# Finer and uneven gather segments, a data-driven wait for the last groups, and a ninth gather slot carved from idle buffers

A Trainium2 kernel in raw Bass, reviewed for correctness before it was run.

## The reference

~~~python
import numpy as np
import jax
import jax.numpy as jnp
def _softmax(x, axis=-1):
    return jax.nn.softmax(x, axis=axis)
def _gelu(x):
    return jax.nn.gelu(x, approximate=True)
def _silu(x):
    return jax.nn.silu(x)
def _sigmoid(x):
    return jax.nn.sigmoid(x)
def _layernorm(x, axis=-1, eps=1e-05):
    m = jnp.mean(x, axis=axis, keepdims=True)
    v = jnp.var(x, axis=axis, keepdims=True)
    return (x - m) / jnp.sqrt(v + eps)
def _scatter_add(tgt, idx, src, axis=0):
    return tgt.at[idx].add(src)
def _segment_sum(src, seg, n):
    return jax.ops.segment_sum(src, seg, n)
kernel_name = 'mk_adj_ffn_d1_adj_r2_b0073f'
def setup_inputs(seed: int=0):
    np.random.seed(seed)
    _w = jnp.asarray
    def _rec_inputs():
        import jax
        import jax.numpy as jnp
        _gk = jax.random.key(seed)
        x = -0.0002928 + 1 * jax.random.normal(jax.random.fold_in(_gk, 1), (128, 128, 128), jnp.float32)
        _a = jax.random.bernoulli(jax.random.fold_in(_gk, 2), 0.0625, (128, 128, 128))
        _a = jnp.logical_or(_a, jnp.swapaxes(_a, -1, -2))
        _a = jnp.logical_or(_a, jnp.eye(128, dtype=bool))
        _af = _a.astype(jnp.float32)
        _af = _af * jax.random.uniform(jax.random.fold_in(_gk, 3), (128, 128, 128), jnp.float32, 0.05, 1)
        adj = _af
        return (x, adj)
    x, adj = _rec_inputs()
    def _L0_gnn_setup():
        import jax, jax.numpy as jnp
        import numpy as np
        B, N, D, H = (8, 1024, 128, 512)
        RMS_EPS = 1e-06
        def _rmsnorm(h, w, eps=RMS_EPS):
            var = jnp.mean(jnp.square(h), axis=-1, keepdims=True)
            return h * jax.lax.rsqrt(var + eps) * w
        key = jax.random.key(seed)
        ks = jax.random.split(key, 5)
        x = jax.random.normal(ks[0], (B, N, D), dtype=jnp.float32)
        adjacency = jax.random.uniform(ks[1], (B, N, N), dtype=jnp.float32)
        epsilon = jnp.zeros((), dtype=jnp.float32)
        W1 = jax.random.normal(ks[2], (D, H), dtype=jnp.float32) * (1.0 / np.sqrt(D))
        b1 = jnp.zeros((H,), dtype=jnp.float32)
        rms_weight = jnp.ones((H,), dtype=jnp.float32)
        W2 = jax.random.normal(ks[3], (H, D), dtype=jnp.float32) * (1.0 / np.sqrt(H))
        b2 = jnp.zeros((D,), dtype=jnp.float32)
        return {'x': x, 'adjacency': adjacency, 'epsilon': epsilon, 'W1': W1, 'b1': b1, 'rms_weight': rms_weight, 'W2': W2, 'b2': b2}
    _L0_gnn_all = _L0_gnn_setup()
    _L0_gnn_in = {k: v for k, v in _L0_gnn_all.items() if k in ('epsilon', 'W1', 'b1', 'rms_weight', 'W2', 'b2')}
    del _L0_gnn_all
    def _L0_ffn_setup():
        import jax, jax.numpy as jnp
        import numpy as np
        B, S, H, F, E, K = (8, 2048, 128, 256, 16, 2)
        EPS = 1e-05
        key = jax.random.key(seed)
        ks = jax.random.split(key, 9)
        sc = 0.02
        return {'x': jax.random.normal(ks[0], (B, S, H), dtype=jnp.float32), 'gate_w': jax.random.normal(ks[1], (H, E), dtype=jnp.float32) * sc, 'gate_b': jnp.zeros((E,), dtype=jnp.float32), 'w1': jax.random.normal(ks[2], (E, H, F), dtype=jnp.float32) * sc, 'b1': jnp.zeros((E, F), dtype=jnp.float32), 'w2': jax.random.normal(ks[3], (E, F, H), dtype=jnp.float32) * sc, 'b2': jnp.zeros((E, H), dtype=jnp.float32), 'gamma': jnp.ones((H,), dtype=jnp.float32), 'beta': jnp.zeros((H,), dtype=jnp.float32)}
    _L0_ffn_all = _L0_ffn_setup()
    _L0_ffn_in = {k: v for k, v in _L0_ffn_all.items() if k in ('gate_w', 'gate_b', 'w1', 'b1', 'w2', 'b2', 'gamma', 'beta')}
    del _L0_ffn_all
    return {'x': x, 'adj': adj, 'L0_gnn_epsilon': _L0_gnn_in['epsilon'], 'L0_gnn_W1': _L0_gnn_in['W1'], 'L0_gnn_b1': _L0_gnn_in['b1'], 'L0_gnn_rms_weight': _L0_gnn_in['rms_weight'], 'L0_gnn_W2': _L0_gnn_in['W2'], 'L0_gnn_b2': _L0_gnn_in['b2'], 'L0_ffn_gate_w': _L0_ffn_in['gate_w'], 'L0_ffn_gate_b': _L0_ffn_in['gate_b'], 'L0_ffn_w1': _L0_ffn_in['w1'], 'L0_ffn_b1': _L0_ffn_in['b1'], 'L0_ffn_w2': _L0_ffn_in['w2'], 'L0_ffn_b2': _L0_ffn_in['b2'], 'L0_ffn_gamma': _L0_ffn_in['gamma'], 'L0_ffn_beta': _L0_ffn_in['beta']}
def reference(x, adj, L0_gnn_epsilon, L0_gnn_W1, L0_gnn_b1, L0_gnn_rms_weight, L0_gnn_W2, L0_gnn_b2, L0_ffn_gate_w, L0_ffn_gate_b, L0_ffn_w1, L0_ffn_b1, L0_ffn_w2, L0_ffn_b2, L0_ffn_gamma, L0_ffn_beta):
    import jax
    import jax.numpy as jnp
    def _L0_gnn_ref(x, adjacency, epsilon, W1, b1, rms_weight, W2, b2):
        import jax, jax.numpy as jnp
        import numpy as np
        B, N, D, H = (8, 1024, 128, 512)
        RMS_EPS = 1e-06
        def _rmsnorm(h, w, eps=RMS_EPS):
            var = jnp.mean(jnp.square(h), axis=-1, keepdims=True)
            return h * jax.lax.rsqrt(var + eps) * w
        neighbor_sum = jnp.einsum('bnm,bmd->bnd', adjacency, x)
        agg = epsilon * x + neighbor_sum
        h = jnp.einsum('bnd,dh->bnh', agg, W1) + b1
        h = jax.nn.silu(_rmsnorm(h, rms_weight))
        out = jnp.einsum('bnh,hd->bnd', h, W2) + b2
        return out
    def _L0_ffn_ref(x, gate_w, gate_b, w1, b1, w2, b2, gamma, beta):
        import jax, jax.numpy as jnp
        import numpy as np
        B, S, H, F, E, K = (8, 2048, 128, 256, 16, 2)
        EPS = 1e-05
        gate_logits = x @ gate_w + gate_b
        topk_vals, topk_idx = jax.lax.top_k(gate_logits, K)
        topk_w = jax.nn.softmax(topk_vals, axis=-1)
        h = jax.nn.relu(jnp.einsum('bsh,ehf->bsef', x, w1) + b1)
        expert_out = jnp.einsum('bsef,efh->bseh', h, w2) + b2
        sel = jnp.take_along_axis(expert_out, topk_idx[:, :, :, None], axis=2)
        moe = jnp.sum(topk_w[..., None] * sel, axis=2)
        y = x + moe
        mu = jnp.mean(y, axis=-1, keepdims=True)
        var = jnp.var(y, axis=-1, keepdims=True)
        return (y - mu) / jnp.sqrt(var + EPS) * gamma + beta
    x = x + _L0_gnn_ref(_layernorm(x, axis=-1), adj, L0_gnn_epsilon, L0_gnn_W1, L0_gnn_b1, L0_gnn_rms_weight, L0_gnn_W2, L0_gnn_b2)
    x = x + _L0_ffn_ref(_layernorm(x, axis=-1), L0_ffn_gate_w, L0_ffn_gate_b, L0_ffn_w1, L0_ffn_b1, L0_ffn_w2, L0_ffn_b2, L0_ffn_gamma, L0_ffn_beta)
    return x
_drawn_inputs = setup_inputs
def setup_inputs(seed=0):
    import zlib
    import numpy as np
    out = dict(_drawn_inputs(seed))
    spreads = {'L0_gnn_b1': (0.0, 0.302),
     'L0_gnn_rms_weight': (1.0, 0.2),
     'L0_gnn_b2': (0.0, 0.1),
     'L0_ffn_gate_b': (0.0, 0.268),
     'L0_ffn_b1': (0.0, 0.8),
     'L0_ffn_b2': (0.0, 0.281),
     'L0_ffn_gamma': (1.0, 0.2),
     'L0_ffn_beta': (0.0, 0.1)}
    factors = {'L0_ffn_w1': 3.958, 'L0_ffn_w2': 3.116}
    for name, (base, spread) in spreads.items():
        noise = np.random.default_rng([zlib.crc32(name.encode()), seed]).standard_normal(out[name].shape)
        drawn = base * np.exp(spread * noise) if base else spread * noise
        out[name] = jnp.asarray(drawn.astype(out[name].dtype))
    for name, factor in factors.items():
        out[name] = (out[name] * factor).astype(out[name].dtype)
    return out
~~~

## The kernel before

This version passed the check below.

Parts that the change does not touch are left out, as marked.

~~~python
import concourse.bass as bass
from concourse import mybir
from contextlib import ExitStack
P = 128
NB = 128
GB = 4
NG = NB // GB
D = 128
H = 512
HC = H // P
E = 16
TOPK = 2
F = 256
FC = F // P
TOK = NB * P
ROW = D + 4
TILE = 256
TH = TILE // P
CAP = TOK + TILE
RING = 3
RING2 = 6
NT = TOK * TOPK // TILE + E - 1
CAP_T = CAP // TILE
FIRST = 6
CUTS = tuple(range(4, 26, 3))
FULL_AT = 29
SEGS = CUTS + (FULL_AT,)
NS = len(SEGS) + 2
LAG = 2
MIX_FROM = FIRST + TOPK * P * GB * SEGS[0] // TILE + E - 1 + LAG
MIXED = (NT - MIX_FROM) // GB
RINGM = 8
BLANK = 11
PG = 4
ROOM_M = 6
NQ = NS * E
WROW = F + FC * D + FC
LN_EPS = 1e-5
RMS_EPS = 1e-6
def gnn_moe(nc, x, adj_t, eps, w1, b1, rms_w, w2, b2, gate_w, gate_b, w_exp, b2_exp, gamma, beta, out):
    fp32, bf16, i32, u32 = mybir.dt.float32, mybir.dt.bfloat16, mybir.dt.int32, mybir.dt.uint32
    ALU, ACT, AX = mybir.AluOpType, mybir.ActivationFunctionType, mybir.AxisListType
    dispatched = nc.dram_tensor("dispatched", [(E + 1) * CAP, ROW], fp32, kind="Internal").ap()
    results = nc.dram_tensor("results", [NT * TILE, D], fp32, kind="Internal").ap()
    r_row = nc.dram_tensor("r_row", [RING, GB, P], fp32, kind="Internal").ap()
    b2_split = nc.dram_tensor("b2_split", [3, E * D], bf16, kind="Internal").ap()
    ctx = ExitStack()
    with ctx:
        def sb(name, shape, dt=fp32):
            return ctx.enter_context(nc.sbuf_tensor(name, shape, dt))
        def sem(name):
            return ctx.enter_context(nc.semaphore(name))
# ... lines 53 to 105 left out
        top_i = sb("top_i", [P, GB, 8], u32)
        hot = sb("hot", [P, GB, TOPK, E])
        cnt = sb("cnt", [P, RING, GB, E], bf16)
        carry = sb("carry", [P, RING, GB, E], bf16)
        slot_e = sb("slot_e", [P, GB, E])
        slot_m = sb("slot_m", [P, GB, TOPK, E])
        slot_f = sb("slot_f", [P, GB * TOPK])
        slot_i = sb("slot_i", [P, RING, GB * TOPK], i32)
        slots = sb("slots", [P, NG, GB * TOPK])
        place = sb("place", [P, NG, GB * TOPK], i32)
        above_i = sb("above_i", [P, E], i32)
        above = sb("above", [P, E])
        closer = sb("closer", [P, E])
        nearer = sb("nearer", [P, PG * GB * TOPK])
        t_n = sb("t_n", [P, 2, 2, E])
        tot = sb("tot", [P, E])
        hist = sb("hist", [P, NS - 2, GB, E], bf16)
        nt_i = sb("nt_i", [P, 2, NS, E], i32)
        nt_f = sb("nt_f", [P, NS - 1, E])
        upto_t = sb("upto_t", [P, NS + 1, E])
        run = sb("run", [P, 2, NS, E // 2 + E])
        sum_t = sb("sum_t", [P, NS])
        end_t = sb("end_t", [P, NS, E])
        jump = sb("jump", [P, 2, NS, E])
        cap_t = sb("cap_t", [P, NS, E])
        fill = sb("fill", [P, 2 * E])
        iota_ef = sb("iota_ef", [P, E])
        f_m = sb("f_m", [1, 2, FIRST, E])
        f_s = sb("f_s", [1, 2, FIRST])
        f_r = sb("f_r", [1, FIRST])
        first_table = sb("first_table", [1, FIRST, 2], i32)
        need = sb("need", [1, NS - 2], i32)
        run2 = sb("run2", [P, 2, 3 * E])
        pick = sb("pick", [P, 2 * E])
        room = work[:, :, :, :].rearrange("p a b c -> p (a b c)")
        t_m = sb("t_m", [P, 2, 2, NQ])
        t_s = sb("t_s", [P, 2, 2])
        t_r = sb("t_r", [P, 2])
        t_c = sb("t_c", [P, 3, 2])
        table = sb("table", [1, NT + RING2, 3], i32)
        pad_row = sb("pad_row", [1, E], i32)
        pad = sb("pad", [P, TH, ROW])
        tin = sb("tin", [P, RING2, TH, ROW])
        wts = sb("wts", [P, RING2, WROW])
        tut = sb("tut", [P, 2, TILE])
        hid = sb("hid", [P, 2, FC, TILE])
        gate = sb("gate", [P, 2, TH])
        tout = sb("tout", [P, RING2, TH, D])
        moe = sb("moe", [P, (RINGM - ROOM_M) * GB * TOPK * D])
        n3 = adj_sb
        blank = moe[:, 0:BLANK * D].rearrange("p (a d) -> p a d", d=D)
        results_by_part = results.rearrange("(p a) d -> p a d", p=P)
        g3 = xn
        o3 = agg[:].rearrange("p k (j d) -> p k j d", d=D)
        bank = [ctx.enter_context(nc.psum_tensor(f"bank{k}", [P, 512], fp32)) for k in range(8)]
        h_ps, agg_ps, out_ps, q_ps, misc_ps = bank[0:4], bank[4], bank[5], bank[6], bank[7]
        tut_ps, hid_ps, exp_ps = bank[0:2], bank[2:4], bank[4:6]
        w1_in = sem("w1_in")
        eps_in = sem("eps_in")
        mid_in = sem("mid_in")
# ... lines 166 to 168 left out
        ini2 = sem("ini2")
        made2 = sem("made2")
        gw2_made = sem("gw2_made")
        gram_tr = sem("gram_tr")
# ... lines 173 to 260 left out
        def count(i, n, per=1, each=RING):
            return per * n if i is None else i * (per * each) + per * n
        def has(i, g, n=NG):
            return i is not None or 0 <= g < n
        def pipeline(eng, step, first, lead, turns, last, each=RING):
            for t in range(first, lead):
                step(None, t)
            with eng.Fori(0, turns) as i:
                for k in range(each):
                    step(i, lead + k)
            for t in range(lead + turns * each, last):
                step(None, t)
        P1 = (-7, 7, (NG - 7 - 7) // RING, NG + 3)
        P2 = (-1, 7, (NB - 2) // RING2, NT + 1)
        def moe_of(g):
            k = g % RINGM
            part, k = (room, k) if k < ROOM_M else (moe, k - ROOM_M)
            n = GB * TOPK * D
            return part[:, k * n:(k + 1) * n].rearrange("p (j c d) -> p j c d", j=GB, c=TOPK)
        def tiles_and_groups(eng, tile_step, post_step, tail_step):
            pipeline(eng, tile_step, -1, 7, NG // RING2, MIX_FROM, RING2)
            for t in range(MIX_FROM, NT + 1):
                tile_step(None, t)
                turn, quarter = divmod(t - MIX_FROM, GB)
                if turn < MIXED:
                    post_step(turn, (quarter,))
            for turn in range(MIXED, NG - 1):
                post_step(turn)
            tail_step()
        N_MADE = 6
        N_MADE2 = 14
        def pad_rows(r):
            return dispatched[bass.ds(r, TILE), :].rearrange("(p a) w -> p a w", a=TH)
        block = ctx.enter_context(nc.Block())
        @block.sync
        def _(sp):
            sp.dma_start(w1_sb[:], w1).then_inc(w1_in, 16)
            sp.dma_start(b1_sb[:], b1).then_inc(w1_in, 16)
            def step(i, t):
                g = t + 7
                if has(i, g):
# ... lines 302 to 304 left out
                    b = count(i, g, GB)
                    sp.dma_start(xs[:, bass.ds(b, GB), :], x[:, bass.ds(b, GB), :]).then_inc(x_in[k], 16)
                g = t + 5
                if has(i, g):
                    k = g % RING
                    if g >= RING:
                        sp.wait_ge(agg_done, count(i, g - RING + 1))
                    sp.dma_start(adj_sb[:, k], adj_t[:, bass.ds(count(i, g, GB), GB), :]).then_inc(adj_in[k], 16)
                g = t + 1
                if has(i, g):
# ... lines 315 to 322 left out
                if i is None and t == 0:
                    sp.wait_ge(made2, N_MADE2)
                if has(i, t, NT * TILE // P // BLANK):
                    sp.dma_start(results_by_part[:, bass.ds(count(i, t, BLANK), BLANK), :], blank).then_inc(zeroed, 16)
            pipeline(sp, step, *P1)
            sp.wait_ge(b2_cut, 1)
            sp.dma_start(b2_split.rearrange("k (e d) -> e k d", d=D), b2e_part[:]).then_inc(b2_moved, 16)
            sp.wait_ge(b2_moved, 16)
            sp.dma_start(b2e[:], b2_split).then_inc(b2_in, 16)
            sp.wait_ge(made2, N_MADE2)
            sp.dma_start(pad_rows(E * CAP), pad[:]).then_inc(padded, 16)
            def tile_step(i, t, entries=table):
# ... lines 335 to 337 left out
                if loads or keeps:
                    k = n % RING2
                    lo, hi = 0 if loads else 2, 3 if keeps else 2
                    _, got = nc.values_load_multi_w_load_instructions(
                        entries[0:1, bass.ds(at, 1), lo:hi].rearrange("p t q -> p (t q)"),
                        engines=[mybir.EngineType.SP], min_val=0, max_val=E * CAP,
                        skip_runtime_bounds_check_because="the table holds rows of the tile list alone")
                    if keeps:
                        sp.wait_ge(t_out, count(i, n - RING2 + 1, 1, RING2))
                        d = nc.s_assert_within(got[-1], 0, (NT - 1) * TILE,
                                               skip_runtime_bounds_check_because="tiles lie densely there")
                        sp.dma_start(results[bass.ds(d, TILE), :].rearrange("(a p) d -> p a d", p=P), tout[:, k])\
                            .then_inc(t_kept[k], 16)
                    if loads:
                        r = nc.s_assert_within(got[0], 0, E * CAP,
                                                skip_runtime_bounds_check_because="clamped in the tile list")
                        w = nc.s_assert_within(got[1], 0, (E - 1) * P,
                                                skip_runtime_bounds_check_because="clamped in the tile list")
                        sp.dma_start(tin[:, k], dispatched[bass.ds(r, TILE), :].rearrange("(a p) w -> p a w", p=P))\
                            .then_inc(tin_in[k], 16)
                        sp.dma_start(wts[:, k], w_exp[bass.ds(w, P), :]).then_inc(wts_in[k], 16)
            sp.wait_ge(first_done, 1)
            for k in range(RING):
                sp.wait_ge(scattered[k], 16 * GB * TOPK * len(range(k, FULL_AT, RING)))
            for n in range(RING2):
                tile_step(None, n - 4, entries=first_table)
            sp.wait_ge(pad_done, 1)
            _, starts = nc.values_load_multi_w_load_instructions(
                pad_row[0:1, 0:E // 2], engines=[mybir.EngineType.SP], min_val=0, max_val=E * CAP)
            for r in starts:
                sp.dma_start(pad_rows(r), pad[:]).then_inc(padded, 16)
            for n in range(RING2, FIRST):
                tile_step(None, n - 4, entries=first_table)
            sp.wait_ge(padded, 16 * (E + 1))
            sp.wait_ge(zeroed, NT * TILE // P // BLANK * 16)
            sp.wait_ge(table_done, 1)
            sp.wait_ge(kept_done, 1)
            for k in range(RING):
                sp.wait_ge(scattered[k], 16 * GB * TOPK * len(range(k, NG, RING)))
            def store(g):
                if 0 <= g < NG:
                    sp.wait_ge(p_o, g + 1)
                    sp.dma_start(out[:, g * GB:(g + 1) * GB, :], o3[:, g % RING]).then_inc(stored[g % RING], 16)
            lead = RING2 + 1
            turns = (MIX_FROM - lead) // RING2
            pipeline(sp, tile_step, FIRST - 4, lead, turns, MIX_FROM, RING2)
            for t in range(MIX_FROM, NT + RING2 - 4):
                tile_step(None, t)
                turn, quarter = divmod(t - MIX_FROM, GB)
                if quarter == 3 and turn < MIXED:
                    store(turn - 3)
            for g in range(MIXED - 3, NG):
                store(g)
            for k in range(RING):
                sp.wait_ge(stored[k], 16 * len(range(k, NG, RING)))
        @block.gpsimd
        def _(pool):
            nc.gpsimd.memset(ident[:], 0.0).then_inc(ini, 1)
            nc.gpsimd.memset(ln_eps[:], LN_EPS).then_inc(made, 1)
            nc.gpsimd.memset(ln_eps4[:], 4 * LN_EPS).then_inc(made, 1)
            nc.gpsimd.memset(rms_eps[:], RMS_EPS).then_inc(made, 1)
            nc.gpsimd.memset(ones_f[:], 1.0).then_inc(made, 1)
            pool.wait_ge(ini, 1)
            nc.gpsimd.affine_select(out=ident[:], in_=ident[:], compare_op=ALU.not_equal, fill=1.0, base=0,
                                    pattern=[[-1, P]], channel_multiplier=1).then_inc(made, 1)
            nc.gpsimd.memset(ones_b[:], 1.0).then_inc(made, 1)
            nc.gpsimd.memset(before[:], 1.0).then_inc(ini2, 1)
            nc.gpsimd.memset(rows[:], 0.0).then_inc(ini2, 1)
            nc.gpsimd.memset(pad[:], 0.0).then_inc(ini2, 1)
            nc.gpsimd.memset(carry[:, 0], 0.0).then_inc(made2, 1)
            nc.gpsimd.iota(iota_e[:], pattern=[[1, E]], base=0, channel_multiplier=0).then_inc(made2, 1)
            nc.gpsimd.iota(base_i[:], pattern=[[CAP, E]], base=0, channel_multiplier=0).then_inc(made2, 1)
            nc.gpsimd.iota(above_i[:], pattern=[[CAP, E]], base=CAP, channel_multiplier=0).then_inc(made2, 1)
            nc.gpsimd.memset(moe[:, 0:BLANK * D], 0.0).then_inc(made2, 1)
            nc.gpsimd.iota(iota_ti[:], pattern=[[P, 2]], base=0, channel_multiplier=1).then_inc(made2, 1)
            pool.wait_ge(ini2, 3)
            nc.gpsimd.affine_select(out=before[:], in_=before[:], compare_op=ALU.is_gt, fill=0.0, base=0,
                                    pattern=[[1, P]], channel_multiplier=-1).then_inc(made2, 1)
            for values, full, back in ((cap_t[:], CAP_T, (1 - E) * CAP_T), (jump[:, 1], 1, 1 - E)):
                nc.gpsimd.memset(values[:, :, 0:E - 1], float(full)).then_inc(made2, 1)
                nc.gpsimd.memset(values[:, 0:NS - 1, E - 1:E], float(back)).then_inc(made2, 1)
                nc.gpsimd.memset(values[:, NS - 1:NS, E - 1:E], float(full)).then_inc(made2, 1)
            nc.gpsimd.memset(hot[:], 0.0).then_inc(made2, 1)
            pool.wait_ge(made2, N_MADE2)
            def step(i, t):
                g = t - 3
                if has(i, g):
                    k = g % RING
                    pool.wait_ge(slot_done, count(i, g + 1))
                    pool.wait_ge(tanh_done, count(i, g + 1))
                    pool.nop(nofuse=True)
                    for n in range(GB * TOPK):
                        nc.gpsimd.indirect_dma_start(
                            dispatched, bass.IndirectOffsetOnAxis(slot_i[:, k, n:n + 1], 0),
                            rows[:, k, n // TOPK, n % TOPK, :], None).then_inc(scattered[k], 16)
            pipeline(pool, step, *P1)
            pool.wait_ge(x1_done, NG)
            pool.wait_ge(need_done, 1)
            _, needs = nc.values_load_multi_w_load_instructions(
                need[0:1, :], engines=[mybir.EngineType.Pool], min_val=FIRST, max_val=NT)
            for g in range(NG):
                if g == 0 or g in SEGS[:-1]:
                    pool.wait_ge(t_out, needs[len([c for c in SEGS if c <= g])])
                elif g == SEGS[-1]:
                    for k in range(RING2):
                        pool.wait_ge(t_kept[k], 16 * len(range(k, NT, RING2)))
                if g % PG == 0:
                    pool.wait_ge(place_done, g // PG + 1)
                if g >= RINGM:
                    pool.wait_ge(p_n, g - RINGM + 1)
                pool.nop(nofuse=True)
                for n in range(GB * TOPK):
                    nc.gpsimd.indirect_dma_start(
                        moe_of(g)[:, n // TOPK, n % TOPK, :], None, results,
                        bass.IndirectOffsetOnAxis(place[:, g, n:n + 1], 0)).then_inc(moe_in[g % RINGM], 16)
        @block.tensor
        def _(pe):
            pe.wait_ge(w1_in, 32)
            pe.wait_ge(made, N_MADE)
            for c in range(HC):
                last = nc.tensor.transpose(h_ps[0][:, c * P:(c + 1) * P], w1_sb[:, c * P:(c + 1) * P], ident[:])
            last.then_inc(gram_tr, 1)
            pe.wait_ge(gram_ev, 3)
# ... lines 461 to 469 left out
            def step(i, t):
# ... lines 471 to 495 left out
                if has(i, g):
                    k = g % RING
                    if i is None and g == 0:
                        pe.wait_ge(made2, N_MADE2)
                    pe.wait_ge(cnt_done, count(i, g + 1))
                    if g >= 1:
# ... lines 502 to 514 left out
                if has(i, g):
                    k = g % RING
                    pe.wait_ge(rs_done[2], count(i, g + 1))
                    if has(i, g + 1):
                        pe.wait_ge(agg_out, count(i, g + 2))
                    nc.tensor.transpose(agg_ps[0:GB, 0:P], rs[:, 2, k, :], ident[:]).then_inc(rb_done, 1)
                g = t + 2
                if has(i, g):
# ... lines 523 to 557 left out
                if has(i, g):
                    pe.wait_ge(prod_done, count(i, g + 1))
                    for j in range(GB):
                        last = nc.tensor.matmul(q_ps[:, j:j + 1], prod[:, j * P:(j + 1) * P], ones_f[:],
                                                start=True, stop=True)
                    last.then_inc(ms_done, 1)
                g = t - 2
                if has(i, g):
                    if i is None and g == 0:
                        pe.wait_ge(gw2_made, 1)
                    pe.wait_ge(ut_out, count(i, g + 1))
                    for j in range(GB):
                        last = nc.tensor.matmul(misc_ps[:, j * E:(j + 1) * E], ut[:, j * P:(j + 1) * P],
                                                gw2_sb[:], start=True, stop=True)
                    last.then_inc(lg_done, 1)
                if i is None and t == NG - 1:
                    pe.wait_ge(hist_done, NS - 2)
                    pe.wait_ge(ms_out, NG)
                    for j in range(GB):
                        last = nc.tensor.matmul(q_ps[:, 0:(NS - 2) * E].rearrange("p (s e) -> p s e", e=E), ones_b[:],
                                                hist[:, :, j, :], start=(j == 0), stop=(j == GB - 1))
                    last.then_inc(past_done, 1)
            pipeline(pe, step, *P1)
            pe.wait_ge(carry_done, NG)
            pe.wait_ge(slote_done, NG)
            pe.wait_ge(ms_out, NG)
            for j in range(GB):
                last = nc.tensor.matmul(misc_ps[:, 0:E], ones_b[:], carry[:, NG % RING, j, :],
                                        start=(j == 0), stop=(j == GB - 1))
            last.then_inc(tot_done, 1)
            pe.wait_ge(cols_done, 1)
            for q in range(2):
                nc.tensor.transpose(q_ps[0:1, q * (P + E):q * (P + E) + P], t_c[:, q, 0:1], ident[:])
                last = nc.tensor.transpose(q_ps[0:1, q * (P + E) + P:(q + 1) * (P + E)], t_c[0:E, q, 1:2],
                                           ident[0:E, 0:E])
            last.then_inc(rows_done, 1)
            pe.wait_ge(back_done, 1)
            nc.tensor.transpose(misc_ps[0:1, 0:P], t_c[:, 2, 0:1], ident[:])
            nc.tensor.transpose(misc_ps[0:1, P:P + E], t_c[0:E, 2, 1:2], ident[0:E, 0:E]).then_inc(rows_done, 1)
            def tile_step(i, t):
                n = t - 1
# ... lines 599 to 624 left out
                if has(i, n, NT):
                    k = n % RING2
                    pe.wait_ge(t_relu, count(i, n + 1, 1, RING2))
                    if n >= 2:
                        pe.wait_ge(t_out, count(i, n - 1, 1, RING2))
                    nc.tensor.matmul(exp_ps[n % 2][:, 0:TH * D].rearrange("p (a d) -> p a d", d=D), ones_b[0:3, :],
                                     b2e[0:3, bass.ds(e, D)].unsqueeze(1).broadcast_to([3, TH, D]),
# ... lines 632 to 644 left out
        def _(act):
# ... lines 646 to 655 left out
            def step(i, t):
# ... lines 657 to 678 left out
                if has(i, g):
                    k = g % RING
                    if i is None and g == 0:
                        act.wait_ge(made2, N_MADE2)
                    if g >= RING:
                        act.wait_ge(scattered[k], count(i, g // RING, 16 * GB * TOPK, 1))
                    act.wait_ge(nb_done[1], count(i, g + 1))
                    act.nop(nofuse=True)
# ... lines 687 to 777 left out
        def _(dve):
# ... lines 779 to 783 left out
            def setup_gram():
                dve.wait_ge(w1_in, 32)
                nc.vector.tensor_tensor(b1_sq[:], b1_sb[:], b1_sb[:], ALU.mult).then_inc(gram_ev, 1)
                dve.wait_ge(gram_ev, 1)
                nc.vector.tensor_reduce(b1_sum[:], b1_sq[:], axis=AX.X, op=ALU.add).then_inc(gram_ev, 1)
                dve.wait_ge(gram_tr, 1)
                nc.vector.tensor_copy(w1t_sb[:].rearrange("p c d -> p (c d)"), h_ps[0][:, :]).then_inc(gram_ev, 1)
# ... lines 791 to 802 left out
            def setup_tiles():
                dve.wait_ge(made2, N_MADE2)
                dve.wait_ge(late_in, 16 * 3)
                link(nc.vector.tensor_copy(base_e[:], base_i[:]))
# ... lines 807 to 813 left out
                nc.vector.tensor_copy(b2e_part[:, 2], b2e_rest[:, 1]).then_inc(b2_cut, 1)
            def tiles_of(totals, s, n, more):
                link(nc.vector.tensor_scalar(nt_i[:, 0, s:s + n, :], totals, float(more), None, ALU.add))
                link(nc.vector.tensor_single_scalar(nt_i[:, 1, s:s + n, :], nt_i[:, 0, s:s + n, :],
# ... lines 818 to 824 left out
            def segments(s, n):
                link(nc.vector.tensor_tensor(run[:, 0, s:s + n, E // 2:], upto_t[:, s + 1:s + 1 + n, :],
                                             upto_t[:, s:s + n, :], ALU.subtract))
                running_sum(s, n)
                link(nc.vector.tensor_tensor(end_t[:, s:s + n, :], run[:, 0, s:s + n, E // 2:],
                                             sum_t[:, s:s + n].unsqueeze(2).broadcast_to([P, n, E]), ALU.add))
                link(nc.vector.tensor_tensor(flat(jump[:, 0, s:s + n]), flat(upto_t[:])[:, s * E + 1:(s + n) * E + 1],
                                             flat(upto_t[:])[:, (s + 1) * E:(s + n + 1) * E], ALU.subtract))
                link(nc.vector.tensor_tensor(jump[:, 0, s:s + n], jump[:, 0, s:s + n], cap_t[:, s:s + n], ALU.add))
            def first_tiles():
                dve.wait_ge(past_done, 1)
                past = q_ps[:, 0:(NS - 2) * E].rearrange("p (s e) -> p s e", e=E)
                tiles_of(past[:, 0:NS - 2], 0, NS - 2, TILE - 1)
                tiles_of(past[:, NS - 3:NS - 2], NS - 2, 1, 0)
                link(nc.vector.tensor_copy(nt_f[:], nt_i[:, 1, 0:NS - 1, :]))
                full = nt_f[:, NS - 2, :]
                link(nc.vector.tensor_tensor(pick[:, 0:E], full, nt_f[:, 0, :], ALU.min))
                link(nc.vector.tensor_tensor(pick[:, E:], full, pick[:, 0:E], ALU.subtract))
                link(nc.vector.tensor_copy(run2[:, 0, E:], pick[:]))
                for step in range(5):
                    a, b = run2[:, step % 2], run2[:, (step + 1) % 2]
                    link(nc.vector.tensor_tensor(b[:, E:], a[:, E:], a[:, E - (1 << step):3 * E - (1 << step)], ALU.add))
                link(nc.vector.scalar_tensor_tensor(out=fill[:], in0=pick[:], scalar=float(FIRST),
                                                    in1=run2[:, 1, E:], op0=ALU.add, op1=ALU.subtract))
                link(nc.vector.scalar_tensor_tensor(out=fill[:], in0=fill[:], scalar=0.0, in1=pick[:],
                                                    op0=ALU.max, op1=ALU.min))
                link(nc.vector.tensor_tensor(upto_t[:, 1, :], fill[:, 0:E], fill[:, E:], ALU.add))
                link(nc.vector.tensor_tensor(upto_t[:, 2:NS, :], nt_f[:, 0:NS - 2, :],
                                             upto_t[:, 1:2, :].broadcast_to([P, NS - 2, E]), ALU.max))
                link(nc.vector.tensor_reduce(sum_t[:], upto_t[:, 0:NS, :], axis=AX.X, op=ALU.add))
                nc.vector.tensor_scalar(need[:], sum_t[0:1, 2:NS], float(LAG), None, ALU.add).then_inc(need_done, 1)
                segments(0, NS - 1)
                across = lambda a: a.unsqueeze(1).broadcast_to([1, FIRST, E])
                link(nc.vector.tensor_tensor(f_m[:, 0], across(end_t[0:1, 0, :]),
                                             iota_ef[0:1, 0:FIRST].unsqueeze(2).broadcast_to([1, FIRST, E]),
                                             ALU.is_le))
                link(nc.vector.tensor_tensor(f_m[:, 1], f_m[:, 0], across(jump[0:1, 0, 0, :]), ALU.mult))
                link(nc.vector.tensor_reduce(f_s[:], f_m[:], axis=AX.X, op=ALU.add))
                link(nc.vector.tensor_tensor(f_r[:], f_s[:, 1, :], iota_ef[0:1, 0:FIRST], ALU.add))
                link(nc.vector.tensor_scalar(first_table[:, :, 0], f_r[:], float(TILE), None, ALU.mult))
                nc.vector.tensor_scalar(first_table[:, :, 1], f_s[:, 0, :], float(P), None, ALU.mult)\
                    .then_inc(first_done, 1)
            def pair_statistics(ln, k, q, rows_of_two):
# ... lines 868 to 883 left out
            def step(i, t):
# ... lines 885 to 890 left out
                if i is None and t == 2:
                    nc.vector.memset(run[:], 0.0).then_inc(cleared, 1)
                    nc.vector.memset(upto_t[:, 0, :], 0.0).then_inc(cleared, 1)
                    nc.vector.memset(run2[:], 0.0).then_inc(cleared, 1)
                    dve.wait_ge(cleared, 3)
# ... lines 896 to 945 left out
                if has(i, g):
# ... lines 947 to 952 left out
                    nc.vector.tensor_tensor(slot_m[:], hot[:],
                                            slot_e[:].unsqueeze(2).broadcast_to([P, GB, TOPK, E]), ALU.mult)\
                        .then_inc(slotm_done, 1)
                    dve.wait_ge(slotm_done, count(i, g + 1))
                    nc.vector.tensor_reduce(slot_f[:], slot_m[:].rearrange("p j c e -> p (j c) e"),
                                            axis=AX.X, op=ALU.add).then_inc(slotf_done, 1)
                    dve.wait_ge(slotf_done, count(i, g + 1))
                    nc.vector.tensor_copy(slot_i[:, k, :], slot_f[:]).then_inc(slot_done, 1)
                    nc.vector.tensor_copy(slots[:, bass.ds(count(i, g), 1), :].rearrange("p o n -> p (o n)"), slot_f[:])\
                        .then_inc(slots_done, 1)
                    if (g + 1 in CUTS or g + 1 == FULL_AT) if i is None else g % RING == 0:
                        cut = NS - 3 if i is None and g + 1 == FULL_AT else count(i, (g - RING) // RING, 1, 1)
                        dve.wait_ge(carry_done, count(i, g + 1))
                        nc.vector.tensor_copy(hist[:, bass.ds(cut, 1)].rearrange("p s j e -> p (s j e)"),
                                              carry[:, (k + 1) % RING].rearrange("p j e -> p (j e)"))\
                            .then_inc(hist_done, 1)
                g = t
                if has(i, g):
                    k = g % RING
                    dve.wait_ge(rb_in[k], count(i, g // RING + 1, 16, 1))
                    for c in range(HC):
                        dve.wait_ge(h_done, count(i, HC * g + c + 1, 1, RING * HC))
                        nc.vector.scalar_tensor_tensor(out=work[:, k, c, :], in0=h_ps[c][:, :],
# ... lines 976 to 1005 left out
                if has(i, g):
                    dve.wait_ge(ms_done, count(i, g + 1))
                    nc.vector.tensor_scalar(msv[:, g % RING], q_ps[:, 0:GB], b1_norm[:, 0:1], 0.0,
                                            ALU.add, ALU.max).then_inc(ms_out, 1)
                if i is None and t == NG:
                    first_tiles()
# ... lines 1012 to 1026 left out
            nc.vector.tensor_scalar(t_c[:, 1], t_s[:, 1], float(E - 1), float(P), ALU.min, ALU.mult)\
                .then_inc(cols_done, 1)
            link(nc.vector.tensor_scalar(closer[:], upto_t[:, NS, :], float(-CAP_T), float(TILE), ALU.add, ALU.mult))
            link(nc.vector.scalar_tensor_tensor(out=closer[:, E - 1:E], in0=upto_t[:, NS, 0:1], scalar=float(-TILE),
                                                in1=closer[:, E - 1:E], op0=ALU.mult, op1=ALU.add))
            link(nc.vector.tensor_scalar(t_r[:], t_r[:], float(TILE), None, ALU.mult))
            link(nc.vector.tensor_tensor(t_n[:, 0], t_r[:].unsqueeze(2).broadcast_to([P, 2, E]),
                                         above[:].unsqueeze(1).broadcast_to([P, 2, E]), ALU.is_ge))
            link(nc.vector.tensor_tensor(t_n[:, 1], t_n[:, 0], closer[:].unsqueeze(1).broadcast_to([P, 2, E]), ALU.mult))
            link(nc.vector.tensor_reduce(t_c[:, 2], t_n[:, 1], axis=AX.X, op=ALU.add))
            nc.vector.tensor_tensor(t_c[:, 2], t_c[:, 2], t_r[:], ALU.add).then_inc(back_done, 1)
            dve.wait_ge(rows_done, 1)
            found = q_ps[0:1, 0:2 * (P + E)].rearrange("p (q t) -> p q t", q=2)
            nc.vector.tensor_copy(table[:, 0:NT, 0:2].rearrange("p t q -> p q t"), found[:, :, 0:NT])\
                .then_inc(table_done, 1)
            dve.wait_ge(rows_done, 2)
            nc.vector.tensor_copy(table[:, RING2:, 2], misc_ps[0:1, 0:NT]).then_inc(kept_done, 1)
            dve.wait_ge(u_done, NG)
            dve.wait_ge(slots_done, NG)
            over = prod[:].rearrange("p (n e) -> p n e", e=E)
            of_entries = lambda a: a.unsqueeze(1).broadcast_to([P, PG * GB * TOPK, E])
            def places(i, c):
                groups = bass.ds(count(i, c, PG, 1), PG)
                own = slots[:, groups, :].rearrange("p g n -> p (g n)")
                link_p = count(i, 3 * c, 1, 3)
                nc.vector.tensor_tensor(over, own.unsqueeze(2).broadcast_to([P, PG * GB * TOPK, E]), of_entries(above[:]),
                                        ALU.is_ge).then_inc(over_done, 1)
                dve.wait_ge(over_done, link_p + 1)
                nc.vector.tensor_tensor(over, over, of_entries(closer[:]), ALU.mult).then_inc(over_done, 1)
                dve.wait_ge(over_done, link_p + 2)
                nc.vector.tensor_reduce(nearer[:], over, axis=AX.X, op=ALU.add).then_inc(over_done, 1)
                dve.wait_ge(over_done, link_p + 3)
                nc.vector.tensor_tensor(place[:, groups, :].rearrange("p g n -> p (g n)"), own, nearer[:], ALU.add)\
                    .then_inc(place_done, 1)
            places(None, 0)
            def tile_step(i, t):
                n = t + 1
                if has(i, n, NT):
                    dve.wait_ge(t_tr, count(i, n + 1, 1, RING2))
                    if n >= 2:
                        dve.wait_ge(t_h, count(i, n - 1, 1, RING2))
                    nc.vector.tensor_copy(tut[:, n % 2, :], tut_ps[n % 2][:, 0:TILE]).then_inc(t_ut, 1)
                n = t - 1
                if has(i, n, NT):
# ... lines 1071 to 1074 left out
                if has(i, b, NG):
                    xb = xs[:, bass.ds(count(i, b, GB, RING2), GB), :]
                    nc.vector.tensor_tensor(xb, xb, beta_sb[:, :].unsqueeze(1).broadcast_to([P, GB, D]), ALU.add)\
                        .then_inc(beta_in, 1)
                if has(i, n, NT):
                    if n >= LAG:
                        dve.wait_ge(t_kept[(n - LAG) % RING2], count(i, (n - LAG) // RING2 + 1, 16, 1))
                    dve.wait_ge(t_o, count(i, n + 1, 1, RING2))
                    dve.wait_ge(t_gate, count(i, n + 1, 1, RING2))
                    for a in range(TH):
                        last = nc.vector.scalar_tensor_tensor(
                            out=tout[:, k, a, :], in0=exp_ps[n % 2][:, a * D:(a + 1) * D],
                            scalar=gate[:, n % 2, a:a + 1], in1=tin[:, k, a, 0:D], op0=ALU.mult, op1=ALU.add)
                    last.then_inc(t_out, 1)
                if i is None and t in (0, 3):
                    places(None, 1 + t // 3)
                if i is not None and t == 7 + RING2 - 1:
                    places(i, 3)
            def scale(g):
                if 0 <= g < NG:
                    k = g % RING
                    dve.wait_ge(p_sd, g + 1)
                    nc.vector.reciprocal(rs[:, 0, k], sd[:, 0, k, :]).then_inc(p_rs, 1)
                    dve.wait_ge(p_rs, g + 1)
# ... lines 1099 to 1101 left out
            def add_up(g):
                both = moe_of(g)
                dve.wait_ge(moe_in[g % RINGM], 16 * GB * TOPK * (g // RINGM + 1))
                nc.vector.tensor_tensor(both[:, :, 0, :], both[:, :, 0, :], both[:, :, 1, :], ALU.add)\
                    .then_inc(p_sum, 1)
# ... lines 1107 to 1148 left out
def kernel(**inputs):
# ... lines 1150 to 1170 left out
    args = [nc.dram_tensor(f"in_{k}", v.shape, mybir.dt.from_np(v.dtype), kind="ExternalInput").ap()
            for k, v in arrays.items()]
    out = nc.dram_tensor("out_0", (P, NB, D), mybir.dt.float32, kind="ExternalOutput").ap()
# ... lines 1174 to 1177 left out
~~~

## The change

The gather of expert results back to tokens should start as early as each group allows. The cut points become an uneven list `SEGS`, fed by a per-group history in `hist`, and the last groups wait only for the tiles that really hold tokens instead of all `NT`. Two empty steps on the Vector engine carry `t_out` past `NT` so that this wait can always be met. The `moe` buffer is dropped: gathers use `rows` once its scatters are done, which gives nine slots, and the zeros for `results` come from `tout`.

~~~diff
--- before.py
+++ after.py
@@ -21,16 +21,15 @@
 RING2 = 6
 NT = TOK * TOPK // TILE + E - 1
 CAP_T = CAP // TILE
 FIRST = 6
-CUTS = tuple(range(4, 26, 3))
 FULL_AT = 29
-SEGS = CUTS + (FULL_AT,)
+SEGS = (3, 4, 7, 8, 11, 15, 19, 23, 27, FULL_AT)
 NS = len(SEGS) + 2
 LAG = 2
-MIX_FROM = FIRST + TOPK * P * GB * SEGS[0] // TILE + E - 1 + LAG
+MIX_FROM = max(FIRST + 4 * min(c for c in SEGS if c > g) + E - 1 + LAG - 4 * g for g in range(FULL_AT))
 MIXED = (NT - MIX_FROM) // GB
-RINGM = 8
+RINGM = 9
 BLANK = 11
 PG = 4
 ROOM_M = 6
 NQ = NS * E
@@ -118,9 +117,9 @@
         closer = sb("closer", [P, E])
         nearer = sb("nearer", [P, PG * GB * TOPK])
         t_n = sb("t_n", [P, 2, 2, E])
         tot = sb("tot", [P, E])
-        hist = sb("hist", [P, NS - 2, GB, E], bf16)
+        hist = sb("hist", [P, FULL_AT, GB, E], bf16)
         nt_i = sb("nt_i", [P, 2, NS, E], i32)
         nt_f = sb("nt_f", [P, NS - 1, E])
         upto_t = sb("upto_t", [P, NS + 1, E])
         run = sb("run", [P, 2, NS, E // 2 + E])
@@ -133,9 +132,11 @@
         f_m = sb("f_m", [1, 2, FIRST, E])
         f_s = sb("f_s", [1, 2, FIRST])
         f_r = sb("f_r", [1, FIRST])
         first_table = sb("first_table", [1, FIRST, 2], i32)
-        need = sb("need", [1, NS - 2], i32)
+        need = sb("need", [1, NS - 1], i32)
+        need_f = sb("need_f", [1, 1])
+        done_w = sb("done_w", [1, 1])
         run2 = sb("run2", [P, 2, 3 * E])
         pick = sb("pick", [P, 2 * E])
         room = work[:, :, :, :].rearrange("p a b c -> p (a b c)")
         t_m = sb("t_m", [P, 2, 2, NQ])
@@ -150,11 +151,11 @@
         tut = sb("tut", [P, 2, TILE])
         hid = sb("hid", [P, 2, FC, TILE])
         gate = sb("gate", [P, 2, TH])
         tout = sb("tout", [P, RING2, TH, D])
-        moe = sb("moe", [P, (RINGM - ROOM_M) * GB * TOPK * D])
+        more_room = rows[:].rearrange("p k b c w -> p (k b c w)")
         n3 = adj_sb
-        blank = moe[:, 0:BLANK * D].rearrange("p (a d) -> p a d", d=D)
+        blank = tout[:].rearrange("p k a d -> p (k a) d")[:, 0:BLANK]
         results_by_part = results.rearrange("(p a) d -> p a d", p=P)
         g3 = xn
         o3 = agg[:].rearrange("p k (j d) -> p k j d", d=D)
         bank = [ctx.enter_context(nc.psum_tensor(f"bank{k}", [P, 512], fp32)) for k in range(8)]
@@ -273,14 +274,14 @@
         P1 = (-7, 7, (NG - 7 - 7) // RING, NG + 3)
         P2 = (-1, 7, (NB - 2) // RING2, NT + 1)
         def moe_of(g):
             k = g % RINGM
-            part, k = (room, k) if k < ROOM_M else (moe, k - ROOM_M)
+            part, k = (room, k) if k < ROOM_M else (more_room, k - ROOM_M)
             n = GB * TOPK * D
             return part[:, k * n:(k + 1) * n].rearrange("p (j c d) -> p j c d", j=GB, c=TOPK)
         def tiles_and_groups(eng, tile_step, post_step, tail_step):
             pipeline(eng, tile_step, -1, 7, NG // RING2, MIX_FROM, RING2)
-            for t in range(MIX_FROM, NT + 1):
+            for t in range(MIX_FROM, NT + 1 + LAG):
                 tile_step(None, t)
                 turn, quarter = divmod(t - MIX_FROM, GB)
                 if turn < MIXED:
                     post_step(turn, (quarter,))
@@ -355,8 +356,9 @@
                                                 skip_runtime_bounds_check_because="clamped in the tile list")
                         sp.dma_start(tin[:, k], dispatched[bass.ds(r, TILE), :].rearrange("(a p) w -> p a w", p=P))\
                             .then_inc(tin_in[k], 16)
                         sp.dma_start(wts[:, k], w_exp[bass.ds(w, P), :]).then_inc(wts_in[k], 16)
+            sp.wait_ge(zeroed, NT * TILE // P // BLANK * 16)
             sp.wait_ge(first_done, 1)
             for k in range(RING):
                 sp.wait_ge(scattered[k], 16 * GB * TOPK * len(range(k, FULL_AT, RING)))
             for n in range(RING2):
@@ -368,9 +370,8 @@
                 sp.dma_start(pad_rows(r), pad[:]).then_inc(padded, 16)
             for n in range(RING2, FIRST):
                 tile_step(None, n - 4, entries=first_table)
             sp.wait_ge(padded, 16 * (E + 1))
-            sp.wait_ge(zeroed, NT * TILE // P // BLANK * 16)
             sp.wait_ge(table_done, 1)
             sp.wait_ge(kept_done, 1)
             for k in range(RING):
                 sp.wait_ge(scattered[k], 16 * GB * TOPK * len(range(k, NG, RING)))
@@ -407,9 +408,9 @@
             nc.gpsimd.memset(carry[:, 0], 0.0).then_inc(made2, 1)
             nc.gpsimd.iota(iota_e[:], pattern=[[1, E]], base=0, channel_multiplier=0).then_inc(made2, 1)
             nc.gpsimd.iota(base_i[:], pattern=[[CAP, E]], base=0, channel_multiplier=0).then_inc(made2, 1)
             nc.gpsimd.iota(above_i[:], pattern=[[CAP, E]], base=CAP, channel_multiplier=0).then_inc(made2, 1)
-            nc.gpsimd.memset(moe[:, 0:BLANK * D], 0.0).then_inc(made2, 1)
+            nc.gpsimd.memset(tout[:], 0.0).then_inc(made2, 1)
             nc.gpsimd.iota(iota_ti[:], pattern=[[P, 2]], base=0, channel_multiplier=1).then_inc(made2, 1)
             pool.wait_ge(ini2, 3)
             nc.gpsimd.affine_select(out=before[:], in_=before[:], compare_op=ALU.is_gt, fill=0.0, base=0,
                                     pattern=[[1, P]], channel_multiplier=-1).then_inc(made2, 1)
@@ -431,17 +432,14 @@
                             dispatched, bass.IndirectOffsetOnAxis(slot_i[:, k, n:n + 1], 0),
                             rows[:, k, n // TOPK, n % TOPK, :], None).then_inc(scattered[k], 16)
             pipeline(pool, step, *P1)
             pool.wait_ge(x1_done, NG)
-            pool.wait_ge(need_done, 1)
+            pool.wait_ge(need_done, 2)
             _, needs = nc.values_load_multi_w_load_instructions(
-                need[0:1, :], engines=[mybir.EngineType.Pool], min_val=FIRST, max_val=NT)
+                need[0:1, :], engines=[mybir.EngineType.Pool], min_val=FIRST, max_val=NT + LAG)
             for g in range(NG):
-                if g == 0 or g in SEGS[:-1]:
+                if g == 0 or g in SEGS:
                     pool.wait_ge(t_out, needs[len([c for c in SEGS if c <= g])])
-                elif g == SEGS[-1]:
-                    for k in range(RING2):
-                        pool.wait_ge(t_kept[k], 16 * len(range(k, NT, RING2)))
                 if g % PG == 0:
                     pool.wait_ge(place_done, g // PG + 1)
                 if g >= RINGM:
                     pool.wait_ge(p_n, g - RINGM + 1)
@@ -570,12 +568,12 @@
                         last = nc.tensor.matmul(misc_ps[:, j * E:(j + 1) * E], ut[:, j * P:(j + 1) * P],
                                                 gw2_sb[:], start=True, stop=True)
                     last.then_inc(lg_done, 1)
                 if i is None and t == NG - 1:
-                    pe.wait_ge(hist_done, NS - 2)
+                    pe.wait_ge(hist_done, FULL_AT)
                     pe.wait_ge(ms_out, NG)
                     for j in range(GB):
-                        last = nc.tensor.matmul(q_ps[:, 0:(NS - 2) * E].rearrange("p (s e) -> p s e", e=E), ones_b[:],
+                        last = nc.tensor.matmul(q_ps[:, 0:FULL_AT * E].rearrange("p (s e) -> p s e", e=E), ones_b[:],
                                                 hist[:, :, j, :], start=(j == 0), stop=(j == GB - 1))
                     last.then_inc(past_done, 1)
             pipeline(pe, step, *P1)
             pe.wait_ge(carry_done, NG)
@@ -832,11 +830,18 @@
                                              flat(upto_t[:])[:, (s + 1) * E:(s + n + 1) * E], ALU.subtract))
                 link(nc.vector.tensor_tensor(jump[:, 0, s:s + n], jump[:, 0, s:s + n], cap_t[:, s:s + n], ALU.add))
             def first_tiles():
                 dve.wait_ge(past_done, 1)
-                past = q_ps[:, 0:(NS - 2) * E].rearrange("p (s e) -> p s e", e=E)
-                tiles_of(past[:, 0:NS - 2], 0, NS - 2, TILE - 1)
-                tiles_of(past[:, NS - 3:NS - 2], NS - 2, 1, 0)
+                past = q_ps[:, 0:FULL_AT * E].rearrange("p (s e) -> p s e", e=E)
+                by_four = q_ps[:, 0:(FULL_AT - 1) * E].rearrange("p (b c e) -> p b c e", c=4, e=E)
+                whole = nt_i[:, 0, 0:4].rearrange("p (b c) e -> p b c e", c=2)
+                link(nc.vector.tensor_scalar(whole, by_four[:, 0:2, 2:4], float(TILE - 1), None, ALU.add))
+                link(nc.vector.tensor_scalar(nt_i[:, 0, 4:9], by_four[:, 2:7, 2], float(TILE - 1), None, ALU.add))
+                link(nc.vector.tensor_scalar(nt_i[:, 0, 9:10], past[:, FULL_AT - 1:FULL_AT], float(TILE - 1), None,
+                                             ALU.add))
+                link(nc.vector.tensor_scalar(nt_i[:, 0, 10:11], past[:, FULL_AT - 1:FULL_AT], 0.0, None, ALU.add))
+                link(nc.vector.tensor_single_scalar(nt_i[:, 1, 0:NS - 1], nt_i[:, 0, 0:NS - 1],
+                                                    TILE.bit_length() - 1, op=ALU.arith_shift_right))
                 link(nc.vector.tensor_copy(nt_f[:], nt_i[:, 1, 0:NS - 1, :]))
                 full = nt_f[:, NS - 2, :]
                 link(nc.vector.tensor_tensor(pick[:, 0:E], full, nt_f[:, 0, :], ALU.min))
                 link(nc.vector.tensor_tensor(pick[:, E:], full, pick[:, 0:E], ALU.subtract))
@@ -851,9 +856,9 @@
                 link(nc.vector.tensor_tensor(upto_t[:, 1, :], fill[:, 0:E], fill[:, E:], ALU.add))
                 link(nc.vector.tensor_tensor(upto_t[:, 2:NS, :], nt_f[:, 0:NS - 2, :],
                                              upto_t[:, 1:2, :].broadcast_to([P, NS - 2, E]), ALU.max))
                 link(nc.vector.tensor_reduce(sum_t[:], upto_t[:, 0:NS, :], axis=AX.X, op=ALU.add))
-                nc.vector.tensor_scalar(need[:], sum_t[0:1, 2:NS], float(LAG), None, ALU.add).then_inc(need_done, 1)
+                nc.vector.tensor_scalar(need[:, 0:NS - 2], sum_t[0:1, 2:NS], float(LAG), None, ALU.add).then_inc(need_done, 1)
                 segments(0, NS - 1)
                 across = lambda a: a.unsqueeze(1).broadcast_to([1, FIRST, E])
                 link(nc.vector.tensor_tensor(f_m[:, 0], across(end_t[0:1, 0, :]),
                                              iota_ef[0:1, 0:FIRST].unsqueeze(2).broadcast_to([1, FIRST, E]),
@@ -959,12 +964,11 @@
                     dve.wait_ge(slotf_done, count(i, g + 1))
                     nc.vector.tensor_copy(slot_i[:, k, :], slot_f[:]).then_inc(slot_done, 1)
                     nc.vector.tensor_copy(slots[:, bass.ds(count(i, g), 1), :].rearrange("p o n -> p (o n)"), slot_f[:])\
                         .then_inc(slots_done, 1)
-                    if (g + 1 in CUTS or g + 1 == FULL_AT) if i is None else g % RING == 0:
-                        cut = NS - 3 if i is None and g + 1 == FULL_AT else count(i, (g - RING) // RING, 1, 1)
+                    if has(i, g, FULL_AT):
                         dve.wait_ge(carry_done, count(i, g + 1))
-                        nc.vector.tensor_copy(hist[:, bass.ds(cut, 1)].rearrange("p s j e -> p (s j e)"),
+                        nc.vector.tensor_copy(hist[:, bass.ds(count(i, g), 1)].rearrange("p s j e -> p (s j e)"),
                                               carry[:, (k + 1) % RING].rearrange("p j e -> p (j e)"))\
                             .then_inc(hist_done, 1)
                 g = t
                 if has(i, g):
@@ -1038,8 +1042,10 @@
             dve.wait_ge(rows_done, 1)
             found = q_ps[0:1, 0:2 * (P + E)].rearrange("p (q t) -> p q t", q=2)
             nc.vector.tensor_copy(table[:, 0:NT, 0:2].rearrange("p t q -> p q t"), found[:, :, 0:NT])\
                 .then_inc(table_done, 1)
+            link(nc.vector.tensor_reduce(need_f[:], upto_t[0:1, NS, :], axis=AX.X, op=ALU.add))
+            nc.vector.tensor_scalar(need[:, NS - 2:], need_f[:], float(LAG), None, ALU.add).then_inc(need_done, 1)
             dve.wait_ge(rows_done, 2)
             nc.vector.tensor_copy(table[:, RING2:, 2], misc_ps[0:1, 0:NT]).then_inc(kept_done, 1)
             dve.wait_ge(u_done, NG)
             dve.wait_ge(slots_done, NG)
@@ -1085,8 +1091,11 @@
                         last = nc.vector.scalar_tensor_tensor(
                             out=tout[:, k, a, :], in0=exp_ps[n % 2][:, a * D:(a + 1) * D],
                             scalar=gate[:, n % 2, a:a + 1], in1=tin[:, k, a, 0:D], op0=ALU.mult, op1=ALU.add)
                     last.then_inc(t_out, 1)
+                elif i is None and NT <= n < NT + LAG:
+                    dve.wait_ge(t_kept[(n - LAG) % RING2], 16 * ((n - LAG) // RING2 + 1))
+                    nc.vector.memset(done_w[:], 0.0).then_inc(t_out, 1)
                 if i is None and t in (0, 3):
                     places(None, 1 + t // 3)
                 if i is not None and t == 7 + RING2 - 1:
                     places(i, 3)
~~~

## The check

The check is the build for the chip, then a run in the instruction-level simulator with its race detector on. The run must end, and the outputs must be finite and agree with the reference within bounds. The ways it can end:

A. it passes
B. a data race: two accesses to the same memory (SBUF, PSUM or DRAM) that nothing orders, a PSUM bank conflict among them
C. a semaphore race: a wait that different increments can meet, or an increment or clear that is not ordered with a wait and can change what the wait sees
D. deadlock or hang: instructions wait on each other for ever, whether the build finds the cycle, the simulator stops, or the run times out
E. NaN or inf turns up in an output or on the way
F. wrong values: finite, but they differ from the reference by more than the check allows
G. a read of memory that was never written or still holds another tile's data, or an access out of bounds
H. the build refuses the kernel: no space, an operand or instruction that the hardware rules do not allow, or a check of the builder such as low-precision accumulation
I. the chip stops the program with an error

## The review, before the run

**`rows` as gather slots 6 to 8.** It holds 3·4·2·132 = 3168 words per partition, and three slots need 3072. Its last earlier readers are the scatter DMAs. Before it loads tile 6, SP waits for `scattered[k]` over all `NG` groups. Pool's first gather waits `t_out >= needs[0]`. `fill` sums to FIRST = 6, because at least 116 − 15 full tiles exist by group 29, so every need is at least 8. Tile 7 was therefore loaded after every scatter landed. Ordered.

**`tout` as the source of zeros.** The Pool memset replaces the old one, and `made2` still counts 14. `blank` is 11 of 12 rows. There are 286/11 = 26 zeroing DMAs. SP's wait on `zeroed` (416) now precedes the first tile load, and DVE writes `tout` only after PE has used a loaded tile. Ordered, also against the later writes to `results`.

**`hist`.** `has(i, g, FULL_AT)` is always true inside the loop. The loop covers t = 7..24, and Pool's scatter at g = t − 3 uses the same slots, so g stays far below 29. The index `count(i, g)` is g. There are 29 increments, and PE waits for `FULL_AT`. The old code made the same copy for every third group, under the same `carry_done` wait, so the ring of `carry` gains no new kind of reuse.

**`q_ps`.** The matmul now writes 29·16 = 464 columns, inside one bank of 512. It waits `ms_out >= NG`, as before. The hidden earlier uses of the bank are presumed finished by then. The later transposes wait for `cols_done`, which follows DVE's linked reads.

**Segment indices.** `by_four[:, 0:2, 2:4]` picks history rows 2, 3, 6, 7, which are cuts 3, 4, 7, 8. `by_four[:, 2:7, 2]` picks 10, 14, 18, 22, 26, which are 11 to 27 in fours. Row 28 gives cut 29 and the full count. That makes 11 rows = NS − 1 with NS = 12. The shift is 8. Each write is linked before it is read.

**`need`.** Ten entries come from `sum_t[0:1, 2:NS]`, and the eleventh from row NS of `upto_t`. At g = 29 the index is 10. Pool waits `need_done` 2, so both writes are in. The total is at most 143, so need is at most 145 = NT + LAG.

**`t_out`.** There are 143 tiles plus two memsets, at n = 143 and 144, which steps t = 144 and 145 reach. Reaching total + 2 means DVE has waited for `t_kept` of every tile below total. Tail tiles keep to rows from total·256 on, which no gather reads. Gathers beside other tiles' stores were already allowed before.

**Deadlock.** The largest distance from g to the next cut is 4, so `MIX_FROM` = 23 + 16 = 39 and MIXED = 26, both unchanged. At turn g the DVE has signalled 39 + 4g tiles, and the need is at most 23 + 4(g + 4). Group 29 waits for the end of the tiles that hold tokens. The two added steps run before turn 26, and their guards on NT make them empty for other work.

**Space.** `moe` frees 8 KiB per partition and `hist` adds about 2.5 KiB. Pool holds 11 loaded values instead of 9. One more `moe_in` semaphore is likely, though its declaration is hidden.

**Numerics.** Counts in bf16 are at most 32 per cell, so they are exact. Only the tile order changes.

**Least trusted place.** `nc.vector.memset(done_w[:], 0.0).then_inc(t_out, 1)` runs twice on one cell. The wait between the two is on `t_kept` of tile 142, which does not follow from the first memset. Only the order of the Vector queue separates the two writes. The Trainium skill's VectorE page describes a held-back next op and shows stale reads after writes, but no reordered writes. Nothing reads the cell. A detector that demands a semaphore even for two writes of one in-order engine would object here.

A 0.68, B 0.16, C 0.02, D 0.04, E 0.01, F 0.03, G 0.02, H 0.03, I 0.01

Forecast: A.

## The result

The version failed with a data race.

~~~text
RaceCondition: Single-core race (core 0)
WRITE(done_w) without proper synchronization with prior op WRITE(done_w) which is DVE instruction #2112, but this WRITE is only synchronized with DVE instructions through #2111.
Prior Instruction I-11656 : DVE Memset wait:S[t_kept3]>=384 out=[dt.float32@done_w_set:[[1, 1], [1, 1]]] mode=Const constant=0  update:S[t_out]++1
Current Instruction I-11658 : DVE Memset wait:S[t_kept4]>=384 out=[dt.float32@done_w_set:[[1, 1], [1, 1]]] mode=Const constant=0  update:S[t_out]++1
~~~

## The repair

A later version passed the same check. Against the failing version:

~~~diff
--- before.py
+++ after.py
@@ -129,19 +129,19 @@
         cap_t = sb("cap_t", [P, NS, E])
         fill = sb("fill", [P, 2 * E])
         iota_ef = sb("iota_ef", [P, E])
         f_m = sb("f_m", [1, 2, FIRST, E])
         f_s = sb("f_s", [1, 2, FIRST])
         f_r = sb("f_r", [1, FIRST])
         first_table = sb("first_table", [1, FIRST, 2], i32)
         need = sb("need", [1, NS - 1], i32)
         need_f = sb("need_f", [1, 1])
-        done_w = sb("done_w", [1, 1])
+        done_w = sb("done_w", [1, LAG])
         run2 = sb("run2", [P, 2, 3 * E])
         pick = sb("pick", [P, 2 * E])
         room = work[:, :, :, :].rearrange("p a b c -> p (a b c)")
         t_m = sb("t_m", [P, 2, 2, NQ])
         t_s = sb("t_s", [P, 2, 2])
         t_r = sb("t_r", [P, 2])
         t_c = sb("t_c", [P, 3, 2])
         table = sb("table", [1, NT + RING2, 3], i32)
         pad_row = sb("pad_row", [1, E], i32)
@@ -1088,19 +1088,19 @@
                     dve.wait_ge(t_o, count(i, n + 1, 1, RING2))
                     dve.wait_ge(t_gate, count(i, n + 1, 1, RING2))
                     for a in range(TH):
                         last = nc.vector.scalar_tensor_tensor(
                             out=tout[:, k, a, :], in0=exp_ps[n % 2][:, a * D:(a + 1) * D],
                             scalar=gate[:, n % 2, a:a + 1], in1=tin[:, k, a, 0:D], op0=ALU.mult, op1=ALU.add)
                     last.then_inc(t_out, 1)
                 elif i is None and NT <= n < NT + LAG:
                     dve.wait_ge(t_kept[(n - LAG) % RING2], 16 * ((n - LAG) // RING2 + 1))
-                    nc.vector.memset(done_w[:], 0.0).then_inc(t_out, 1)
+                    nc.vector.memset(done_w[:, n - NT:n - NT + 1], 0.0).then_inc(t_out, 1)
                 if i is None and t in (0, 3):
                     places(None, 1 + t // 3)
                 if i is not None and t == 7 + RING2 - 1:
                     places(i, 3)
             def scale(g):
                 if 0 <= g < NG:
                     k = g % RING
                     dve.wait_ge(p_sd, g + 1)
                     nc.vector.reciprocal(rs[:, 0, k], sd[:, 0, k, :]).then_inc(p_rs, 1)
~~~

## Which parts matter

Each of these was run through the same check:

- only the part of the repair at lines 138 to 138 (from `done_w = sb("done_w", [1, 1])`) of the failing version: failed with a data race, as before
- only the part of the repair at lines 1097 to 1097 (from `nc.vector.memset(done_w[:], 0.0).then_inc(t_out, 1)`) of the failing version: was refused by the build ("IndexError: slice (Some(1), Some(2), None) for dimension 1 is out of range [0, 1] for [1, 1] /   line 775, in gnn_moe: @block.vector /   line 1157, in _: tiles_and_groups(dve, tile_step, post_step, tail_step)")

## Why

**The fault.** The two empty steps at the end of the Vector engine's tile work write the same cell. `done_w = sb("done_w", [1, 1])` holds one element, and `nc.vector.memset(done_w[:], 0.0).then_inc(t_out, 1)` runs once for each n in `NT <= n < NT + LAG`. NT is 128 + 15 = 143 and LAG is 2, so n is 143 and then 144.

**The two waits.** For n = 143 the wait is `t_kept[141 % 6]` = `t_kept[3]` at 16·(141 // 6 + 1) = 384. For n = 144 it is `t_kept[142 % 6]` = `t_kept[4]`, also at 384. These are the `S[t_kept3]>=384` and `S[t_kept4]>=384` of the prior and the current instruction, so the tool's pair is exactly these two steps.

**Why the second wait orders nothing.**
- `t_kept[4]` reaches 384 when the store of tile 142 lands.
- SP issues that store after `sp.wait_ge(t_out, count(i, n - RING2 + 1, 1, RING2))`, where n is 148 for tile 142, so it waits for 143.
- The 143rd increment of `t_out` comes from tile 142's last `scalar_tensor_tensor`. The first memset makes the 144th.
- The second memset is therefore ordered after the end of tile 142's work, but not after the first memset.

The message says this: the prior write is DVE instruction #2112, and the current one is "only synchronized with DVE instructions through #2111". That #2111 is tile 142's last instruction fits this count, but the message does not name it. Queue order on the Vector engine did not count as an ordering of these two writes.

**The repair.** The memset line removes the overlap. With `done_w[:, n - NT:n - NT + 1]` the first step writes column 0 and the second column 1, so no byte is written twice and there is nothing to order. The declaration `sb("done_w", [1, LAG])` only provides the second column.

The runs of the parts agree. With the wider tile alone, both memsets still cover the whole of it, and the race remains. With the new slice alone, the build refuses `slice (Some(1), Some(2), None)` on a tile of `[1, 1]`. Both lines are needed together.

This is a cure and does not merely silence the check: the conflicting accesses are gone. The `t_kept` waits and the two increments of `t_out` are unchanged, so Pool's last wait keeps its meaning.

**What has nothing to do with it.** The new `SEGS`, the longer `hist`, the ninth gather slot in `rows`, the zeros taken from `tout`, and `need` are untouched by the repair, and the repaired version passed with them as they are.

**What is not settled.** A wait on `t_out` at 144 before the second memset should also give the missing order with a single cell (not run).

## On a chip

By the code, no wrong value can follow: both memsets write 0.0, nothing shown reads `done_w`, and Pool only counts `t_out`. The Trainium skill's TensorE page also says that VectorE's queue is strict FIFO. On what is shown only the checker objects; no run on a chip is shown.

## The review in hindsight

The review found the right line and even the right reason: the wait between the memsets is on `t_kept` of tile 142, "which does not follow from the first memset". It then forecast A, with 0.16 on B, so it named the cause but chose another letter.

The sentence "Only the order of the Vector queue separates the two writes" is true. The step that went wrong is the weight then given to the argument that the page it names shows no reordered writes and that nothing reads the cell. That answers whether a chip would be harmed. It does not answer whether the race detector accepts queue order, which the review raised in its closing words and left at 0.16.

The code pointed the other way. The shown chains on the Vector engine carry a semaphore wait between dependent instructions: the `link(...)` calls (as their use suggests, since the definition is left out), `dve.wait_ge(slotm_done, count(i, g + 1))` after the write of `slot_m`, and the `over_done` waits in `places`. A repeated write of `tut[:, n % 2, :]` comes after a wait on `t_h`, which by its name and count stands behind PE's use of the earlier contents (its increment is left out). Those cases involve reads, so they do not prove the rule for two bare writes. Still, `done_w` was a place where a buffer was rewritten with no semaphore path from its earlier write, and that called for B.

The check found no fault in what the other closings cover: the repaired version passed with those parts unchanged.

## What to carry to other kernels

When an instruction is added on the Vector engine only to raise a semaphore, check its output like any other: if it runs more than once, check that each run has its own bytes, or that a wait between the runs follows from the earlier one, or that an explicit drain stands between them. Here the race detector did not take the order of the Vector engine's queue as ordering two writes to the same bytes, though both wrote the same constant. The matmuls that accumulate `hist` into `q_ps` have no wait between them and passed, so the same is not shown for every engine. For a wait that stands between them, count which increment it really proves; here it proved the 143rd of `t_out`, one short of the 144th that was needed.
